# Macaron block: FP4 feed-forward halves around causal multi-head attention

A Trainium2 kernel in raw Bass, and a series of changes to it. Each change is traced through the code, then its result is given.

The kernel normalises chunks of 512 tokens, runs a half-step gated feed-forward, causal attention over 16 heads, and a second half-step feed-forward. Packed 4-bit weights arrive by DMA; VectorE's `decode` turns them into fp16 code words, GPSIMD's `decoded` multiplies them by their scales, TensorE transposes them, and ScalarE and VectorE split each weight into a high and a low fp16 part. The list `first` interleaves weight preparation with the first chunk's 32 gate and up products, and `the_order` lays out the remaining work; the compute engines walk the same lists. Engines are ordered only by named semaphores: `s_code`, `s_vals`, `s_wt`, `s_wh` and `s_wl` pass a weight down the line, while `s_dve` and `s_pool` count steps inside VectorE and GPSIMD through `own` and `step[0]`.

## The inputs

The reference program's inputs, by name, type and shape:

~~~text
L0_attn_x: float32 [1, 2048, 256]
L0_attn_w_project: float32 [768, 256]
L0_attn_w_out: float32 [256, 256]
L0_ffn_gate_W_packed: int32 [2048, 128]
L0_ffn_gate_scales: float32 [2048, 8]
L0_ffn_up_W_packed: int32 [2048, 128]
L0_ffn_up_scales: float32 [2048, 8]
L0_ffn_down_W_packed: int32 [256, 1024]
L0_ffn_down_scales: float32 [256, 64]
~~~

## The kernel

This version passes the check below. Parts that the changes do not touch are left out, as marked.

~~~python
import concourse.bass as bass
from concourse import mybir
from contextlib import ExitStack
def macaron_block(nc, x, w_project, w_out, gate_packed, gate_scales, up_packed, up_scales,
                  down_packed, down_scales, out):
    f32, f16, i32, u8 = mybir.dt.float32, mybir.dt.float16, mybir.dt.int32, mybir.dt.uint8
    ALU, ACT, AX = mybir.AluOpType, mybir.ActivationFunctionType, mybir.AxisListType
    P = 128
    T, D = x.shape[1], x.shape[2]
    F = gate_packed.shape[0]
    BLK = D // gate_scales.shape[1]
    HEADS, HD = 16, D // 16
    TT = T // P
    CT = 512
    NCH = T // CT
    TPC = CT // P
    NT = F // P
    KT = D // P
    NJ = NT // 2
    EPS = 1e-5
    GH = 4
    NG = HEADS // GH
    NPAIR = HEADS // 2
    BIG = 30000.0
    MSCALE = 256.0
    MSCALE_PAIR = 0x5C005C00
    EXP_SCALE = float(HD) ** -0.5
    X_POW, W_POW, P_POW, V_POW = 11, 12, 14, 6
    I_POW = -8
    FP4_POW = 14
    ctx = ExitStack()
    with ctx:
        def sb(name, shape, dt):
            return ctx.enter_context(nc.sbuf_tensor(name, shape, dt))
        def sem(name):
            return ctx.enter_context(nc.semaphore(name))
        xres = sb("xres", [P, TT * D], f32)
        xT = [sb(f"xT{k}", [P, 2, KT, CT], f16) for k in range(2)]
        wg = sb("wg", [P, 2, KT, F], f16)
        wu = sb("wu", [P, 2, KT, F], f16)
        wd = sb("wd", [P, NT, 2 * D], f16)
        wp = sb("wp", [P, 2, KT, 3 * D], f16)
        wo = sb("wo", [P, KT, 2 * D], f16)
        v1 = sb("v1", [P, TT, HEADS, HD + 1], f32)
        ident = sb("ident", [P, P], f32)
# ... lines 46 to 96 left out
        qk_dram = nc.dram_tensor("qk_split", [2, 4, P, T], f16, kind="Internal").ap()
        ps = ctx.enter_context(nc.psum_tensor("ps", [P, 8 * 512], f32))
        def bank(b, n=512, at=0):
            return ps[:, 512 * b + at:512 * b + at + n]
        s_scales, s_down_in = sem("scales_in"), sem("down_packed_in")
        s_packed = [[sem(f"{m}_packed_in{q}") for q in range(4)] for m in ("gate", "up")]
        s_proj_in, s_out_in = sem("proj_in"), sem("w_out_in")
        s_x = [sem(f"x_in{k}") for k in range(NCH)]
        s_x_back = sem("x_in0_back")
        s_yn_first, s_xt_first, s_xh_first = sem("first_normalised"), sem("first_half_transposed"), sem("first_half_high")
        s_const = sem("constants")
        s_pool = sem("pool_step")
        s_dve = sem("dve_step")
        s_amax, s_amax_rows = sem("amax"), sem("amax_in_rows")
        s_amax_diag, s_amax_all = sem("amax_on_diagonal"), sem("amax_on_all_partitions")
# ... lines 112 to 119 left out
        s_gelu, s_prod = sem("gelu_done"), sem("product_done")
        s_ihigh, s_inter = sem("inter_high"), sem("inter_ready")
        s_down_done, s_half, s_resid = sem("down_products"), sem("residual_half"), sem("residual_done")
        s_qkh = sem("qk_high")
        s_qk_out, s_ones = sem("qk_in_dram"), sem("key_ones")
        s_kstack = [sem(f"key_stacks_in{k}") for k in range(NCH)]
        s_qstack = [sem(f"query_stacks_in{k}") for k in range(NCH)]
        s_slot, s_slot_read = sem("slot_written"), sem("slot_read")
        s_mneg = sem("maxima_ready")
        s_mdma = [sem("max_rows_in0"), sem("max_rows_in1")]
        s_score, s_p, s_pv, s_o = sem("scores"), sem("probs"), sem("pv_done"), sem("o_read")
        s_store = sem("stored")
        block = ctx.enter_context(nc.Block())
        NPIECE = 4
        pieces = [(m, q) for q in range(NPIECE) for m in range(2)] + [(2, q) for q in range(NPIECE)]
        groups = [(("gate", "up", "down")[m], 2 * q + a) for m, q in pieces for a in range(2)] + \
                 [("proj", j) for j in range(3)] + [("out", 0)]
        W_BANKS = 3
        GROUP_AT = (0, 0, 1, 1, 3, 4, 6, 6, 11, 12, 13, 13, 16, 18, 18, 21, 22, 24, 26, 26, 28, 29, 29, 31, 31, 31)
        DECODE_AT = (0, 0, 1, 3, 6, 10, 13, 14, 20, 23)
        OTHER_AT = {10: ("statistics", 0), 12: ("statistics", 1), 14: ("statistics", 2), 16: ("statistics", 3),
                    18: ("widest", 0), 19: ("normalise", 1), 20: ("widest rows", 2), 22: ("widest everywhere", 2),
                    24: ("powers", 2)}
        first = []
        products = [("gate", 0), ("gate", 1)]
        for n in range(NT):
            products += [("up", n)] + ([("gate", n + 2)] if n + 2 < NT else [])
        for i, product in enumerate(products):
            first.append(product)
            first += [("decode", 2 + p) for p, k in enumerate(DECODE_AT) if k == i]
            first += [("weights", 2 + p) for p, k in enumerate(GROUP_AT) if k == i]
            if i in OTHER_AT:
                first.append(OTHER_AT[i])
        steps = [(NG * c + g, c, g, j) for c in range(NCH) for g in range(NG) for j in range(TPC * (c + 1))]
        first_step = {}
        for t, (n, _, _, _) in enumerate(steps):
            first_step.setdefault(n, t)
        NGRP = NG * NCH
        MAIN = [("ffn", 1), ("ffn", 2), ("attention", 0), ("ffn", 3), ("attention", 1), ("ffn", 4), ("attention", 2),
                ("ffn", 5), ("attention", 3), ("ffn", 6), ("ffn", 7)]
        JOBS = [(0, "x"), (1, "x"), (0, "ffn"), (2, "x"), (1, "ffn"), (3, "x"), (2, "ffn"), (0, "attention"),
                (3, "ffn"), (1, "attention"), (2, "attention"), (3, "attention")]
        INPUT_JOB = [0, 1, 3, 5, 7, 9, 10, 11]
        SLOTTED = ("max", "rows", "o", "split", "project", "transpose", "qk", "v")
        def max_units(c, g):
            return [(TPC * c + q, hp, CT * part, min(CT, P * (TPC * c + q + 1) - CT * part), part)
                    for q in range(TPC) for part in range(c + 1) for hp in range(2)]
        def the_order():
            order = []
            pe, act, dve, pool = 0.0, 0.0, 0.0, 0.0
            mode, solo, turn, ring = None, True, 0, 0
            bank_end, end = [0.0] * 8, {("transpose", 1): 0.0}
            gelu_end, prod_end, inter_end, exp_end = {}, {}, {}, []
            pv_next, pv_in_bank = 0, 0.0
            LAG = 0.35
            FFN_UNITS = 36
            chain, project_in = [], []
            todo = []
            for n in range(NGRP):
                todo += [("max", n, u) for u in max_units(n // NG, n % NG)] + [("negate", n, None), ("rows", n, None)]
            todo.reverse()
            COST = {"rows": (0.1, 0.35), "o": (0.25, 1.0), "split": (0.3, 1.15), "project": (0.8, 1.2),
                    "transpose": (1.0, 1.25), "qk": (2.6, 1.3), "v": (2.6, 1.25)}
            def run(kind, cost, ready=0.0):
                nonlocal pe, mode
                pe = max(pe, ready) + (0.1 if kind != mode else 0.0) + cost
                mode = kind
            def banks_of(kind):
                if solo:
                    return ((4, 5), (6, 7))[turn]
                return tuple(5 + (ring + k) % 3 for k in range(2 if kind == "max" else 1))
            def cost_of(item):
                kind, n, u = item
                return 0.03 + u[3] / 2400 + 0.07 * (u[4] == n // NG) if kind == "max" else COST[kind][0]
            def start_of(item):
                kind, n, u = item
                if kind in ("negate", "statistics"):
                    return 0.0
                ready = {"max": ("stacks", n // NG), "rows": ("negate", n), "o": ("copy", NG * (n // TPC) + NG - 1),
                         "split": ("o", n), "project": ("split", n), "transpose": ("normal", n)}.get(kind)
                if kind in ("qk", "v"):
                    ready = ("transpose", 2 + 2 * n)
                return max([end.get(ready, 1e9)] + [bank_end[b] for b in banks_of(kind)])
            def put(item):
                nonlocal pe, act, dve, pool, turn, ring
                kind, n, u = item
                if kind == "negate":
                    dve = end[kind, n] = max(dve, pe) + 1.1
                    order.append(item + (None,))
                    return
                if kind == "statistics":
                    dve = max(dve, pe) + 2.2
                    pool = end["normal", n] = max(pool, dve) + 4.5
# ... lines 213 to 239 left out
            def fill_ffn():
                done = 0
                while done < 2:
                    for queue in (chain, project_in, todo):
                        if queue and start_of(queue[-1]) <= pe + 0.05 and (queue[-1][0] != "max" or dve <= pe + 2.0):
                            done += queue[-1][0] not in ("negate", "statistics", "rows")
                            put(queue.pop())
                            break
                    else:
                        return
# ... lines 250 to 295 left out
            def pv():
                nonlocal pe, act, pv_next, pv_in_bank
                n, c, g, j = steps[pv_next]
                w, last = CT - max(0, P * (j - TPC * c)), j == TPC * (c + 1) - 1
                ready = max(exp_end[2 * pv_next + 1], max(pv_in_bank, bank_end[4]) if j == 0 else 0.0)
                run("columns", 0.03 + 4 * w / 2400, ready)
                order.append(("pv", pv_next, last, None))
                if last:
                    act = end["copy", n] = pv_in_bank = max(act, pe + LAG) + 0.62
                pv_next += 1
# ... lines 306 to 318 left out
            def fill_attention(until, credit):
                while todo:
                    item = todo[-1]
                    start, late = start_of(item), 0.9 if credit >= 1 else 0.0
                    if item[0] == "negate" or start <= pe + max(0.05, late) and \
                            max(start, pe) + cost_of(item) <= until + late:
                        credit -= item[0] == "max"
                        put(todo.pop())
                    else:
                        break
                return credit
            def attention(c):
# ... lines 331 to 334 left out
                for n in range(NG * c, NG * c + NG):
# ... lines 336 to 339 left out
                    for t in range(first_step[n], last_step):
                        j = steps[t][3]
                        w = CT - max(0, P * (j - TPC * c))
                        for hp in range(2):
# ... lines 344 to 350 left out
                            credit = fill_attention(bank_end[2 - b], credit + pace(n, (t, hp)))
                while pv_next < last_step:
                    pv()
                for kind, q in (("o", 0), ("o", 1), ("split", 0), ("o", 2), ("split", 1), ("project", 0), ("o", 3),
                                ("split", 2), ("project", 1), ("split", 3), ("project", 2), ("project", 3)):
                    chain.append((kind, TPC * c + q, None))
                chain.reverse()
            for kind, k in MAIN:
# ... lines 359 to 363 left out
        def in_two(kind, at):
            return kind == "max" and at not in ((4, 5), (6, 7))
        freed_at, place, reads, latest = [], {}, 0, {}
        for kind, n, u, at in slots:
            freed_at.append(max(latest.get(b, 0) for b in at))
            for k, b in enumerate(at):
                latest[b] = reads + (k + 1 if in_two(kind, at) else 1)
            reads += 2 if in_two(kind, at) else 1
            if kind != "max":
                place[kind, n] = reads
        before, seen = [], {"pairs": 0, "groups": 0, "downs": TPC, "slots": 0, "low": 0, "projected": 0}
        for kind, n, u, at in order:
            before.append(dict(seen))
            if kind == "scores":
                seen["pairs"] += 1
            elif kind == "pv" and u:
                seen["groups"] += 1
            elif kind == "down" and u[1] == 3:
                seen["downs"] += 1
            elif kind in SLOTTED:
                seen["slots"] += 1
                if 4 in at:
                    seen["low"] = sum(2 if in_two(x[0], x[3]) else 1 for x in slots[:seen["slots"]])
                if kind == "project":
                    seen["projected"] = seen["slots"]
        def load_packed(queue, m, q):
            dst, src = ((gate_nat, gate_packed), (up_nat, up_packed))[m]
            load_low_bytes_on_top(queue, dst[:, 512 * q:512 * q + 512], src, q, s_packed[m][q])
        def load_low_bytes_on_top(queue, dst, src, q, landed):
            row = 4 * dst.shape[1]
            to, flat = dst.bitcast(u8), src.rearrange("n c -> (n c)").bitcast(u8)
            if q:
                queue.dma_start(to, flat[P * row * q - 3:P * row * (q + 1) - 3].rearrange("(p b) -> p b", b=row))                     .then_inc(landed, 16)
                return
            queue.dma_start(to[1:P, :], flat[row - 3:P * row - 3].rearrange("(p b) -> p b", b=row))                 .then_inc(landed, 16)
            queue.wait_ge(s_pool, 1)
            queue.dma_start(to[0:1, 3:row], flat[0:row - 3].rearrange("(p b) -> p b", p=1)).then_inc(landed, 16)
        def load_scales(queue, dst, src):
            queue.dma_start(dst[:, :, :].rearrange("p (q r) b -> p q (r b)", r=TPC),
                            src.rearrange("(q p r) b -> p q (r b)", p=P, r=TPC)).then_inc(s_scales, 16)
        def load_x(queue, c, tiles, landed):
            queue.dma_start(xres[:, TPC * D * c + D * tiles.start:TPC * D * c + D * tiles.stop]
                            .rearrange("p (n d) -> p n d", d=D),
                            x[0, CT * c + P * tiles.start:CT * c + P * tiles.stop, :]
                            .rearrange("(n p) d -> p n d", p=P)).then_inc(landed, 16)
        ones_row = half_sum[0:3, 0, 0:P]
        @block.sync
        def _(sp):
            load_scales(sp, sg, gate_scales)
            load_packed(sp, 0, 0)
            load_x(sp, 0, slice(2, TPC), s_x_back)
            for q in range(1, NPIECE):
                load_packed(sp, 0, q)
            for k in range(KT):
                load_low_bytes_on_top(sp, down_nat[:, 1024 * k:1024 * k + 1024], down_packed, k, s_down_in)
            sp.dma_start(proj_nat.rearrange("p (m d) -> p m d", d=D),
                         w_project.rearrange("(m p) d -> p m d", p=P)).then_inc(s_proj_in, 16)
            sp.dma_start(out_nat.rearrange("p (m d) -> p m d", d=D),
                         w_out.rearrange("(m p) d -> p m d", p=P)).then_inc(s_out_in, 16)
            for k in range(1, NCH):
                load_x(sp, k, slice(0, TPC), s_x[k])
            def stack_source(c, m0, half, part):
                return qk_dram[part, m0:m0 + 2, :, CT * c:CT * (c + 1)]\
                    .rearrange("m (p a d) t -> a d (m p) t", a=2, d=HD)[half]
            def spread(c):
                cols = slice(CT * c, CT * (c + 1))
                sp.wait_ge(s_slot_read, place["qk", c])
                sp.dma_start(qk_dram[:, :, :, cols].rearrange("s m p t -> p s m t"), qk_flat).then_inc(s_qk_out, 16)
                if c == 0:
                    sp.wait_ge(s_ones, 6)
                sp.wait_ge(s_qk_out, 16 * (c + 1))
                for half in range(2):
                    for row in range(3):
                        r = 64 * half + HD * row
                        sp.dma_start(kreg[r:r + HD, :, cols],
                                     stack_source(c, 2, half, (0, 0, 1)[row])).then_inc(s_kstack[c], 16)
                if c >= 2:
                    sp.wait_ge(s_score, 2 * first_step[NG * (c - 1)])
                for half in range(2):
                    for row in range(3):
                        r = 64 * half + HD * row
                        sp.dma_start(qreg[c % 2][r:r + HD, :, :],
                                     stack_source(c, 0, half, (0, 1, 0)[row])).then_inc(s_qstack[c], 16)
            def load_maxima(n):
                c, g = n // NG, n % NG
                sp.wait_ge(s_slot_read, place["rows", n])
                for a in range(2):
                    r = 64 * a + 3 * HD
                    dst = qreg[c % 2][r:r + 2, 2 * g:2 * g + 2, :].rearrange("r a t -> r (a t)")
                    sp.dma_start(dst.rearrange("r (k q) -> r k q", q=P),
                                 m_rows[16 * a:16 * a + 16, n % 2, :]).then_inc(s_mdma[n % 2], 16)
            def store(c):
                sp.wait_ge(s_resid, 1 + TPC * (NCH + c + 1))
                sp.dma_start(out[0, CT * c:CT * (c + 1), :].rearrange("(n p) d -> p n d", p=P),
                             xres[:, TPC * D * c:TPC * D * (c + 1)].rearrange("p (n d) -> p n d", d=D))\
                  .then_inc(s_store, 16)
            for kind, n, u, at in order:
                if kind == "v":
                    spread(n)
                elif kind == "rows":
                    load_maxima(n)
                elif kind == "down" and n >= NCH and u == (TPC - 1, 3):
                    store(n - NCH)
            sp.wait_ge(s_store, 16 * NCH)
        def normalise(pool, own, job, chunk):
            pool.wait_ge(s_stats, job + 1)
            own(pool.tensor_scalar(neg_mean[:, :], mv[:, :, 0], -1.0, None, ALU.mult))
            own(pool.tensor_scalar(rstd[:, :], mv[:, :, 1], EPS, 2.0 ** (-2 * X_POW), ALU.add, ALU.mult))
            own(pool.tensor_tensor(rstd[:, :], rstd[:, :], minus_half[:, :], ALU.pow))
            if not job:
                pool.sem_inc(s_rstd, 1)
                return
            if job < 3:
                pool.wait_ge(s_xt, job)
            else:
                pool.wait_ge(s_slot, written["transpose", job - 1])
            for n in range(TPC):
                last = pool.tensor_scalar(yn[:, n, :], xres[:, D * (TPC * chunk + n):D * (TPC * chunk + n + 1)],
                                          neg_mean[:, n:n + 1], rstd[:, n:n + 1], ALU.add, ALU.mult)
            last.then_inc(s_yn, 1)
        @block.gpsimd
        def _(pool):
            step = [0]
            def own(ins):
                ins.then_inc(s_pool, 1)
                step[0] += 1
                pool.wait_ge(s_pool, step[0])
            own(pool.memset(kflat[0:1, 0:6144].rearrange("p (m c) -> p m c", m=3)[:, :, 0:1], 0))
            own(pool.memset(ones_row, 1.0))
            own(pool.memset(ident[:, :], 0.0))
            pool.affine_select(out=ident[:, :], in_=ident[:, :], compare_op=ALU.not_equal, fill=1.0,
                               base=0, pattern=[[-1, P]], channel_multiplier=1).then_inc(s_const, 1)
            own(pool.memset(minus_half[:, :], -0.5))
            own(pool.memset(ident16[:, :], 0.0))
            own(pool.affine_select(out=ident16[:, :], in_=ident16[:, :], compare_op=ALU.not_equal, fill=1.0,
                                   base=0, pattern=[[-1, P]], channel_multiplier=1))
            pool.wait_ge(s_scales, 48)
            def decoded(n):
                m, q = pieces[n]
                pool.wait_ge(s_code, n + 1)
                if n >= 4:
                    pool.wait_ge(s_wt, 2 * (n - 4) + 2)
                rows = 4 if m < 2 else KT
                codes = [c.bitcast(f16).rearrange("p (r j two) -> p r j two", r=rows, two=2)[:, :, :, 1]
                         for c in code_pair[n % 2]]
                scales = (sg[:, 4 * q:4 * q + 4, :], su[:, 4 * q:4 * q + 4, :], sd[:, :, 16 * q:16 * q + 16])[m]
                for k in range(2):
                    dst = vals[n % 4].rearrange("p (r k j) -> p r k j", r=rows, k=2)[:, :, k, :]\
                        .rearrange("p r (b e) -> p r b e", e=BLK // 2)
                    last = pool.tensor_tensor(
                        dst, codes[k].rearrange("p r (b e) -> p r b e", e=BLK // 2),
                        scales.unsqueeze(3).to_broadcast(list(dst.shape)), ALU.mult)
                last.then_inc(s_vals, 1)
            decoded(0)
            normalise(pool, own, 0, 0)
            decoded(1)
            for kind, n in first:
                if kind == "decode":
                    decoded(n)
                elif kind == "up":
                    pool.wait_ge(s_ihigh, n + 1)
                    pool.tensor_tensor(inter[:, 1, n, :], prod_ring[:, n % 3, :], inter[:, 0, n, :],
                                       ALU.subtract).then_inc(s_inter, 1)
                elif kind == "normalise":
                    normalise(pool, own, n, JOBS[n][0])
            pool.wait_ge(s_wt, len(groups))
            H = P // 2
            v_half, k_quarter = TT * HEADS * (HD + 1) // 2, NPAIR * T // 2 // 4
            def constants(k):
                if k < 2:
                    pool.memset(v_flat[:, v_half * k:v_half * k + v_half], 1.0).then_inc(s_ones, 1)
                elif k < 6:
                    pool.memset(kflat[:, k_quarter * (k - 2):k_quarter * (k - 1)], MSCALE_PAIR).then_inc(s_ones, 1)
                    if k == 5:
                        pool.memset(tri_a[:, :, :], -BIG)
                        pool.memset(tri_b[:, :, :], -BIG)
                        own(pool.memset(big_id[:, :], 0.0))
                elif k < 8:
# ... lines 542 to 546 left out
                    for u in range(2):
                        pool.affine_select(out=tri_a[rows, u, :], in_=tri_a[rows, u, :], compare_op=ALU.is_gt, fill=0.0,
                                           base=H * u, pattern=[[-1, P]], channel_multiplier=1)
                        last = pool.affine_select(out=tri_b[rows, u, :], in_=tri_b[rows, u, :], compare_op=ALU.is_gt,
                                                  fill=0.0, base=-H * u, pattern=[[1, P]], channel_multiplier=-1)
                    last.then_inc(s_const, 1)
                    pool.wait_ge(s_const, 2 + a)
            for (kind, n, u, at), had in zip(order, before):
                if kind == "statistics":
# ... lines 556 to 565 left out
        def w_bank(k):
            return bank(4 + k % W_BANKS)
        def group_banks(k):
            kind, j = groups[k]
            src = w_bank(k).rearrange("p (k n) -> p k n", k=KT)
            if kind in ("gate", "up", "proj"):
                w = {"gate": wg, "up": wu, "proj": wp}[kind]
                return src, [w[:, s, :, 256 * j:256 * j + 256] for s in range(2)]
            w, a = (wd, 2 * j) if kind == "down" else (wo, 0)
            return src, [w[:, a:a + 2, D * s:D * s + D] for s in range(2)]
        MATRIX = ("gate", "up", "down", "proj", "out")
        def factor(k):
            m = MATRIX.index(groups[k][0])
            return mul_w[:, m:m + 1]
        def down_bank(n):
            return bank(n)
        HALF = CT // 2
        XT_BANKS = [bank(6 + h).rearrange("p (k t) -> p k t", k=KT) for h in range(2)]
        def copy_o(act, n, t):
            c, g = n // NG, n % NG
            if g == 0:
                act.wait_ge(s_qk_out, 16 * min(c + 2, NCH))
                if c:
                    act.wait_ge(s_slot, written["o", TPC * c - 1])
            act.wait_ge(s_pv, t)
            act.activation(oT[:, g, :], bank(4), ACT.Copy).then_inc(s_o, 1)
        @block.scalar
        def _(act):
# ... lines 594 to 596 left out
            for q in range(NPIECE):
                load_packed(act, 1, q)
            act.wait_ge(s_const, 1)
            act.activation(gelu_ring[:, 2, 0:1], ident[:, 0:1], ACT.Gelu_apprx_tanh)
            act.sem_inc(s_gelu, 1)
            def weights_high(k):
                src, (high, _) = group_banks(k)
                act.wait_ge(s_wt, k + 1)
                act.wait_ge(s_scaled, 1 if groups[k][0] in MATRIX[:3] else 2)
                act.activation(high, src, ACT.Copy, scale=factor(k)).then_inc(s_wh, 1)
            def x_high_half(half):
                act.activation(xT[0][:, 0, :, HALF * half:HALF * half + HALF], XT_BANKS[half], ACT.Copy)\
                   .then_inc(s_xh if half else s_xh_first, 1)
            def first_chunk():
# ... lines 611 to 624 left out
                x_high_half(1)
            def high(cc, n, projected=0):
                k = cc * NT + n
                act.wait_ge(s_prod, k + 2)
                if n == 0:
                    act.wait_ge(s_down_done, 1 + TPC * cc)
                if n == NT - 2 and projected:
                    act.wait_ge(s_slot, projected)
                act.activation(inter[:, 0, n, :], prod_ring[:, n % 3, :], ACT.Copy).then_inc(s_ihigh, 1)
# ... lines 634 to 682 left out
        def _(dve):
            step = [0]
            def own(ins):
                ins.then_inc(s_dve, 1)
                step[0] += 1
                dve.wait_ge(s_dve, step[0])
            dve.sem_inc(s_prod, 1)
            dve.sem_inc(s_resid, 1)
            dve.wait_ge(s_scales, 48)
            for k, s in enumerate((sg, su, sd)):
                last = dve.tensor_reduce(amax[:, k:k + 1], s[:, :, :].rearrange("p a b -> p (a b)"), AX.X,
                                         ALU.max, apply_absolute_value=True)
            last.then_inc(s_amax, 1)
            def statistics(chunk, n):
                dve.bn_stats(stats[:, n, :], xres[:, bass.ds(chunk * (TPC * D) + n * D, D)]).then_inc(s_dve, 1)
            def aggregate():
                for n in range(TPC):
                    last = dve.bn_aggr(mv[:, n, :], stats[:, n, :])
                last.then_inc(s_stats, 1)
            def weights_low(k):
                src, (high, low) = group_banks(k)
                dve.wait_ge(s_wh, k + 1)
                dve.scalar_tensor_tensor(out=low, in0=src, scalar=factor(k), in1=high, op0=ALU.mult,
                                         op1=ALU.subtract).then_inc(s_wl, 1)
            def decode(n):
                m, q = pieces[n]
                if m < 2:
                    dve.wait_ge(s_packed[m][q], 16 if q else 32)
                elif q == 0:
                    dve.wait_ge(s_down_in, 48)
                nat = (gate_nat, up_nat, down_nat)[m]
                if m < 2:
                    w = nat[:, 512 * q:512 * q + 512]
                else:
                    w = nat.rearrange("p (k c) -> p k c", k=KT)[:, :, 256 * q:256 * q + 256]
                def like(t):
                    return t if m < 2 else t.rearrange("p (k c) -> p k c", k=KT)
                if n >= 2:
                    dve.wait_ge(s_vals, n - 1)
                low, high = code_pair[n % 2]
                dve.tensor_scalar(like(low), w, 4, 3, ALU.logical_shift_left, ALU.arith_shift_right).then_inc(s_dve, 1)
                dve.tensor_scalar(like(high), w, 3, -0x72000000, ALU.arith_shift_right, ALU.bitwise_and)
                step[0] += 1
                dve.wait_ge(s_dve, step[0])
                last = dve.tensor_scalar(low, low, -0x72000000, None, ALU.bitwise_and)
                last.then_inc(s_code, 1)
            def amax_on_diagonal(turn, count):
                dve.wait_ge(s_amax_rows, turn)
                own(dve.tensor_reduce(amax_top[0:count, :], bank(7, P)[0:count, :], AX.X, ALU.max))
                dve.tensor_tensor(amax_diag[0:count, 0:count], ident[0:count, 0:count],
                                  amax_top[0:count, 0:1].to_broadcast([count, count]), ALU.mult)\
                   .then_inc(s_amax_diag, 1)
            def powers(turn, cols, power):
                dve.wait_ge(s_amax_all, turn)
                r, i = pow_r[:, cols], pow_i[:, cols]
                own(dve.tensor_scalar(r, bank(7, cols.stop - cols.start, P), 2.0 ** -60, None, ALU.max))
                own(dve.tensor_scalar(r.bitcast(i32), r.bitcast(i32), 0x7F800000, None, ALU.bitwise_and))
                own(dve.tensor_scalar(i.bitcast(i32), r.bitcast(i32), -1.0, float(254 << 23), ALU.mult, ALU.add))
                own(dve.tensor_scalar(mul_w[:, cols], i, 2.0 ** power, None, ALU.mult))
            decode(0)
            dve.wait_ge(s_const, 1)
            amax_on_diagonal(1, 3)
            dve.wait_ge(s_x[0], 16)
            for n in range(TPC):
                if n == 2:
                    dve.wait_ge(s_x_back, 16)
                statistics(0, n)
            step[0] += TPC
            dve.wait_ge(s_dve, step[0])
            aggregate()
            powers(1, slice(0, 3), W_POW + FP4_POW)
            dve.sem_inc(s_scaled, 1)
            dve.wait_ge(s_rstd, 1)
            for n in range(TPC):
                dve.tensor_scalar(yn[:, n, :], xres[:, D * n:D * n + D], neg_mean[:, n:n + 1],
                                  rstd[:, n:n + 1], ALU.add, ALU.mult).then_inc(s_yn_first if n < TPC - 1 else s_yn, 1)
            dve.tensor_scalar(kappa[:, :], pow_i[:, 0:1], 2.0 ** (I_POW - X_POW - W_POW), None, ALU.mult)
            dve.tensor_scalar(gelu_in[:, :], pow_r[:, 0:1], 2.0 ** (-X_POW - W_POW), None, ALU.mult)
            def x_low_half(half):
                t = slice(HALF * half, HALF * half + HALF)
                last = dve.tensor_tensor(xT[0][:, 1, :, t], XT_BANKS[half], xT[0][:, 0, :, t], ALU.subtract)
                if half:
                    last.then_inc(s_xl, 1)
# ... lines 766 to 771 left out
            weights_low(1)
            own(dve.tensor_scalar(tmp1[:, :], pow_r[:, 0:1], pow_r[:, 1:2], 0.5 * 2.0 ** (-I_POW - W_POW),
                                  ALU.mult, ALU.mult))
            own(dve.tensor_scalar(s_down[:, :], tmp1[:, :], pow_r[:, 2:3], None, ALU.mult))
            def projections_amax():
                dve.wait_ge(s_proj_in, 16)
                dve.tensor_reduce(amax[:, 3:4], proj_nat, AX.X, ALU.max, apply_absolute_value=True)
                dve.wait_ge(s_out_in, 16)
                dve.tensor_reduce(amax[:, 4:5], out_nat, AX.X, ALU.max,
                                  apply_absolute_value=True).then_inc(s_amax, 1)
            def projections_powers():
                powers(2, slice(3, 5), P_POW)
                dve.tensor_scalar(s_qk[:, :], pow_r[:, 3:4], 2.0 ** (-X_POW - P_POW), None, ALU.mult)
                dve.tensor_scalar(s_out[:, :], pow_r[:, 3:4], pow_r[:, 4:5], 2.0 ** (-V_POW - P_POW),
                                  ALU.mult, ALU.mult).then_inc(s_scaled, 1)
            def product(cc, n):
                k = cc * NT + n
                if n >= 3:
                    dve.wait_ge(s_inter, k - 2)
                dve.wait_ge(s_up, k + 1)
                dve.wait_ge(s_gelu, k + 2)
                dve.scalar_tensor_tensor(out=prod_ring[:, n % 3, :], in0=bank(2 + n % 2), scalar=kappa[:, 0:1],
                                         in1=gelu_ring[:, n % 3, :], op0=ALU.mult, op1=ALU.mult).then_inc(s_prod, 1)
            def residual(cc, n):
                k, row = cc * TPC + n, D * (TPC * (cc % NCH) + n)
                dve.wait_ge(s_down_done, k + 2)
                dst = xres[:, row:row + D]
                dve.scalar_tensor_tensor(out=half_sum[:, n % 2, :], in0=down_bank(n)[:, D:2 * D],
                                         scalar=s_down[:, 0:1], in1=dst, op0=ALU.mult, op1=ALU.add).then_inc(s_half, 1)
                dve.wait_ge(s_half, k + 1)
                dve.scalar_tensor_tensor(out=dst, in0=down_bank(n)[:, 0:D], scalar=s_down[:, 0:1],
                                         in1=half_sum[:, n % 2, :], op0=ALU.mult, op1=ALU.add).then_inc(s_resid, 1)
            def first_chunk():
                for kind, n in first:
# ... lines 806 to 811 left out
                    elif kind == "statistics":
# ... lines 813 to 817 left out
                        if n == TPC - 1:
                            dve.wait_ge(s_dve, step[0])
                            aggregate()
                    elif kind == "widest":
# ... lines 822 to 837 left out
            def maxima(kind, n, unit, at, had):
                c, r = n // NG, n % 2
                if kind == "statistics":
# ... lines 841 to 848 left out
                    step[0] += TPC
                    dve.wait_ge(s_dve, step[0])
                    aggregate()
                    return
# ... lines 853 to 897 left out
                elif kind == "v":
# ... lines 899 to 901 left out
                    dve.tensor_scalar(heads, ps[:, 512 * at[0]:512 * at[0] + 1024].rearrange("p (k e) -> p k e", e=HD),
                                      2.0 ** (V_POW - X_POW - P_POW), None, ALU.mult).then_inc(s_slot_read, 1)
                elif kind == "rows":
                    if n >= 2:
# ... lines 906 to 928 left out
        def _(pe):
            pe.sem_inc(s_down_done, 1)
            pe.wait_ge(s_const, 1)
            def transpose_weights(k):
                kind, j = groups[k]
# ... lines 934 to 960 left out
            def transpose_x(n):
                v = yn[:, n, :].rearrange("p (j k) -> p j k", k=KT)
                for kt in range(KT):
                    last = pe.transpose(XT_BANKS[n // 2][:, kt, P * (n % 2):P * (n % 2) + P], v[:, :, kt], ident[:, :])
                return last
            def three_passes(dst, w, cols, buf=0):
                for kt in range(KT):
                    pe.matmul(dst, w[:, 0, kt, cols], xT[buf][:, 0, kt, :], start=(kt == 0), stop=False)
                    pe.matmul(dst, w[:, 0, kt, cols], xT[buf][:, 1, kt, :], start=False, stop=False)
                    last = pe.matmul(dst, w[:, 1, kt, cols], xT[buf][:, 0, kt, :], start=False, stop=(kt == KT - 1))
                return last
            def gate(cc, n):
                k = cc * NT + n
                if n >= 2:
                    pe.wait_ge(s_gelu, k)
                elif cc:
                    pe.wait_ge(s_resid, 1 + TPC * (cc - 1) + n + 1)
                three_passes(bank(n % 2), wg, slice(P * n, P * n + P)).then_inc(s_gate, 1)
            def up(cc, n):
                k = cc * NT + n
                if n >= 2:
                    pe.wait_ge(s_prod, k)
                elif cc:
                    pe.wait_ge(s_resid, 1 + TPC * (cc - 1) + n + 3)
                three_passes(bank(2 + n % 2), wu, slice(P * n, P * n + P)).then_inc(s_up, 1)
# ... lines 986 to 998 left out
            def first_chunk():
# ... lines 1000 to 1014 left out
                for m in range(TPC):
                    if m == 2:
                        pe.wait_ge(s_wl, len(groups))
                        pe.wait_ge(s_yn, 2)
                        for n in range(TPC):
# ... lines 1020 to 1023 left out
            def amax_rows(turn, cols):
                pe.wait_ge(s_amax, turn)
                pe.transpose(bank(7, P)[0:cols.stop - cols.start, :], amax[:, cols], ident[:, :]).then_inc(s_amax_rows, 1)
            def amax_everywhere(turn, count):
                pe.wait_ge(s_amax_diag, turn)
                pe.matmul(bank(7, count, P), ones_row[0:count, :], amax_diag[0:count, 0:count], start=True, stop=True)\
                  .then_inc(s_amax_all, 1)
# ... lines 1031 to 1044 left out
            pe.wait_ge(s_xl, 2)
            pe.wait_ge(s_wl, len(groups))
            slot = [0]
            def planned(kind, n, unit, at, had):
# ... lines 1049 to 1053 left out
                if kind == "o":
                    i, q = n // TPC, n % TPC
                    pe.wait_ge(s_o, NG * (i + 1))
                    for g in range(NG):
                        last = pe.transpose(bank(at[0], P, P * g), oT[:, g, P * q:P * q + P], ident[:, :])
# ... lines 1059 to 1091 left out
                else:
                    i, hp, k0, w, part = unit
                    if g == 0 and unit[0:3] == (TPC * c, 0, 0):
                        pe.wait_ge(s_kstack[c], 16 * 6)
                        pe.wait_ge(s_qstack[c], 16 * 6)
                        if c == 0:
                            pe.wait_ge(s_const, 3)
                    pair = 2 * g + hp
                    q0, diag = P * (i - TPC * c), P * i - k0
# ... lines 1101 to 1108 left out
            def masked(dst, tri):
                for u in range(2):
                    for a in range(2):
                        rows = slice(64 * a, 64 * a + 64)
                        last = pe.matmul(dst[a][:, 64 * u:64 * u + 64], tri[rows, u, :], big_id[rows, :],
                                         start=False, stop=u == 1)
                return last
# ... lines 1116 to 1132 left out
            def weighted_values(t, had):
                n, c, g, j = steps[t]
                q0 = max(0, P * (j - TPC * c))
                if j == 0:
                    if n:
                        pe.wait_ge(s_o, n)
                    pe.wait_ge(s_slot_read, had["low"])
                    pe.wait_ge(s_slot_read, place["v", c])
                for h in range(GH):
# ... lines 1142 to 1146 left out
            for (kind, n, u, at), had in zip(order, before):
                if kind == "gate":
                    if u == 0:
                        if n > 1:
                            pe.wait_ge(s_slot_read, place["transpose", INPUT_JOB[n]])
                        if had["pairs"]:
                            pe.wait_ge(s_p, had["pairs"])
                    gate(n, u)
                elif kind == "up":
# ... lines 1156 to 1164 left out
_INS = ["L0_attn_x", "L0_attn_w_project", "L0_attn_w_out", "L0_ffn_gate_W_packed", "L0_ffn_gate_scales",
        "L0_ffn_up_W_packed", "L0_ffn_up_scales", "L0_ffn_down_W_packed", "L0_ffn_down_scales"]
def kernel(**inputs):
# ... lines 1168 to 1173 left out
    for name in _INS:
        a = _np.ascontiguousarray(inputs[name])
        arrays[f"in_{name}"] = a
        args.append(nc.dram_tensor(f"in_{name}", a.shape, _mybir.dt.from_np(a.dtype), kind="ExternalInput").ap())
    shape = inputs["L0_attn_x"].shape
    args.append(nc.dram_tensor("out_x", shape, _mybir.dt.float32, kind="ExternalOutput").ap())
# ... lines 1180 to 1183 left out
~~~

## The check

Each version is built for the chip and then run in the instruction-level simulator with its race detector on. The run must end, and the outputs must be finite and agree with the reference within bounds. A version can fail by a data race (a PSUM bank conflict among them), a semaphore race, a deadlock, NaN or inf, wrong values, a read of memory that it has not written, or a refusal by the build. The simulator fills memory that was never written with NaN and refuses most reads of bytes that still belong to an earlier tile.

## Change 1, to the kernel above

~~~diff
--- before.py
+++ after.py
@@ -720,11 +720,11 @@
                 if n >= 2:
                     dve.wait_ge(s_vals, n - 1)
                 low, high = code_pair[n % 2]
-                dve.tensor_scalar(like(low), w, 4, 3, ALU.logical_shift_left, ALU.arith_shift_right).then_inc(s_dve, 1)
-                dve.tensor_scalar(like(high), w, 3, -0x72000000, ALU.arith_shift_right, ALU.bitwise_and)
+                own(dve.tensor_scalar(like(low), w, 4, 3, ALU.logical_shift_left, ALU.arith_shift_right))
+                dve.tensor_scalar(low, low, -0x72000000, None, ALU.bitwise_and).then_inc(s_dve, 1)
+                last = dve.tensor_scalar(like(high), w, 3, -0x72000000, ALU.arith_shift_right, ALU.bitwise_and)
                 step[0] += 1
                 dve.wait_ge(s_dve, step[0])
-                last = dve.tensor_scalar(low, low, -0x72000000, None, ALU.bitwise_and)
                 last.then_inc(s_code, 1)
             def amax_on_diagonal(turn, count):
                 dve.wait_ge(s_amax_rows, turn)
~~~

In decode, the change runs the shift into low under own, masks low in place next, writes high last, and moves the s_code increment to the write of high. Two things are to be checked: whether both the masked low and high are complete when s_code lets decoded read code_pair, and whether step[0] equals the number of s_dve increments at every wait.

`own(...)` around the shift adds one to `s_dve` and one to `step[0]` and then waits, so the shift has landed before the mask reads `low` in place. The write of `high` follows the mask, and `last` names that write, so `last.then_inc(s_code, 1)` belongs to it although the call stands behind the wait. The Trainium skill's PSUM page states that VectorE's queue is strict FIFO. The kernel uses that order elsewhere: one `s_amax` increment on the third reduction stands for all three. `decoded(n)` waits for `s_code` at n + 1, one increment per piece, so it finds the masked `low` and `high` complete. `s_vals` at n - 1 still guards the reuse of `code_pair[n % 2]`.

Per piece, `s_dve` rises by two, from the shift and the mask. `step[0]` rises by two, once in `own` and once in `step[0] += 1`; the write of `high` adds to neither. The first wait stands for the shift and the second for the mask. Both counters leave `decode` having grown equally, so later waits on `step[0]` keep their meaning.

Verdict: it passes the check.

Result: the version passed the check.

## Change 2, to the kernel above

~~~diff
--- before.py
+++ after.py
@@ -3,7 +3,7 @@
 from contextlib import ExitStack
 def macaron_block(nc, x, w_project, w_out, gate_packed, gate_scales, up_packed, up_scales,
                   down_packed, down_scales, out):
-    f32, f16, i32, u8 = mybir.dt.float32, mybir.dt.float16, mybir.dt.int32, mybir.dt.uint8
+    f32, f16, i32 = mybir.dt.float32, mybir.dt.float16, mybir.dt.int32
     ALU, ACT, AX = mybir.AluOpType, mybir.ActivationFunctionType, mybir.AxisListType
     P = 128
     T, D = x.shape[1], x.shape[2]
@@ -388,16 +388,8 @@
                     seen["projected"] = seen["slots"]
         def load_packed(queue, m, q):
             dst, src = ((gate_nat, gate_packed), (up_nat, up_packed))[m]
-            load_low_bytes_on_top(queue, dst[:, 512 * q:512 * q + 512], src, q, s_packed[m][q])
-        def load_low_bytes_on_top(queue, dst, src, q, landed):
-            row = 4 * dst.shape[1]
-            to, flat = dst.bitcast(u8), src.rearrange("n c -> (n c)").bitcast(u8)
-            if q:
-                queue.dma_start(to, flat[P * row * q - 3:P * row * (q + 1) - 3].rearrange("(p b) -> p b", b=row))                     .then_inc(landed, 16)
-                return
-            queue.dma_start(to[1:P, :], flat[row - 3:P * row - 3].rearrange("(p b) -> p b", b=row))                 .then_inc(landed, 16)
-            queue.wait_ge(s_pool, 1)
-            queue.dma_start(to[0:1, 3:row], flat[0:row - 3].rearrange("(p b) -> p b", p=1)).then_inc(landed, 16)
+            queue.dma_start(dst[:, 512 * q:512 * q + 512],
+                            src.rearrange("(q p r) c -> q p (r c)", p=P, r=TPC)[q]).then_inc(s_packed[m][q], 16)
         def load_scales(queue, dst, src):
             queue.dma_start(dst[:, :, :].rearrange("p (q r) b -> p q (r b)", r=TPC),
                             src.rearrange("(q p r) b -> p q (r b)", p=P, r=TPC)).then_inc(s_scales, 16)
@@ -414,8 +406,8 @@
             load_x(sp, 0, slice(2, TPC), s_x_back)
             for q in range(1, NPIECE):
                 load_packed(sp, 0, q)
-            for k in range(KT):
-                load_low_bytes_on_top(sp, down_nat[:, 1024 * k:1024 * k + 1024], down_packed, k, s_down_in)
+            sp.dma_start(down_nat.rearrange("p (k c) -> p k c", k=KT),
+                         down_packed.rearrange("(k p) c -> p k c", p=P)).then_inc(s_down_in, 16)
             sp.dma_start(proj_nat.rearrange("p (m d) -> p m d", d=D),
                          w_project.rearrange("(m p) d -> p m d", p=P)).then_inc(s_proj_in, 16)
             sp.dma_start(out_nat.rearrange("p (m d) -> p m d", d=D),
@@ -488,7 +480,6 @@
                 ins.then_inc(s_pool, 1)
                 step[0] += 1
                 pool.wait_ge(s_pool, step[0])
-            own(pool.memset(kflat[0:1, 0:6144].rearrange("p (m c) -> p m c", m=3)[:, :, 0:1], 0))
             own(pool.memset(ones_row, 1.0))
             own(pool.memset(ident[:, :], 0.0))
             pool.affine_select(out=ident[:, :], in_=ident[:, :], compare_op=ALU.not_equal, fill=1.0,
@@ -707,9 +698,9 @@
             def decode(n):
                 m, q = pieces[n]
                 if m < 2:
-                    dve.wait_ge(s_packed[m][q], 16 if q else 32)
+                    dve.wait_ge(s_packed[m][q], 16)
                 elif q == 0:
-                    dve.wait_ge(s_down_in, 48)
+                    dve.wait_ge(s_down_in, 16)
                 nat = (gate_nat, up_nat, down_nat)[m]
                 if m < 2:
                     w = nat[:, 512 * q:512 * q + 512]
@@ -719,12 +710,14 @@
                     return t if m < 2 else t.rearrange("p (k c) -> p k c", k=KT)
                 if n >= 2:
                     dve.wait_ge(s_vals, n - 1)
-                low, high = code_pair[n % 2]
-                dve.tensor_scalar(like(low), w, 4, 3, ALU.logical_shift_left, ALU.arith_shift_right).then_inc(s_dve, 1)
-                dve.tensor_scalar(like(high), w, 3, -0x72000000, ALU.arith_shift_right, ALU.bitwise_and)
-                step[0] += 1
-                dve.wait_ge(s_dve, step[0])
-                last = dve.tensor_scalar(low, low, -0x72000000, None, ALU.bitwise_and)
+                for k in range(2):
+                    dve.tensor_scalar(like(code_pair[n % 2][k]), w, 28 - 4 * k, 3, ALU.logical_shift_left,
+                                      ALU.arith_shift_right).then_inc(s_dve, 1)
+                for k in range(2):
+                    step[0] += 1
+                    dve.wait_ge(s_dve, step[0])
+                    c = code_pair[n % 2][k]
+                    last = dve.tensor_scalar(c, c, -0x72000000, None, ALU.bitwise_and)
                 last.then_inc(s_code, 1)
             def amax_on_diagonal(turn, count):
                 dve.wait_ge(s_amax_rows, turn)
~~~

The change loads packed weights with plain word-aligned DMAs, drops the kflat memset and the u8 name, and has decode shift and mask both codes of a pair. Two things are to be checked: whether shifts by 28 - 4 * k put each code on the bits that the -0x72000000 mask keeps, and whether 16 on s_packed and s_down_in covers every DMA that decode depends on.

The old loader put byte 4i of the source on top of word i, and `decode` took both codes from bits 24 to 31, so the codes live in a source word's low byte. Now words land unshifted. For k = 0 a left shift of 28 moves bits 0-3 to 28-31; for k = 1 a shift of 24 moves bits 4-7 there. The arithmetic shift by 3 leaves the sign at 31 and puts the other three bits at 27-25. The mask -0x72000000 is 0x8E000000, exactly bits 31, 27, 26 and 25. Two shifts raise `s_dve` by two, and each mask first adds one to `step[0]` and waits, so each in-place read follows its shift.

`load_packed` issues one DMA per (m, q) on its own semaphore, so 16 is all of it. One DMA fills both halves of `down_nat`; its 16 is awaited at q == 0, ahead of the other down pieces on VectorE. Each DMA writes whole rows of all 128 partitions, so no byte needs the dropped memset. `own` counts its own steps, and the loader's `wait_ge(s_pool, 1)` and its use of `u8` left with it.

Verdict: it passes the check.

Result: the version passed the check.

## Change 3, on top of change 1

~~~diff
--- before.py
+++ after.py
@@ -488,7 +488,6 @@
                 ins.then_inc(s_pool, 1)
                 step[0] += 1
                 pool.wait_ge(s_pool, step[0])
-            own(pool.memset(kflat[0:1, 0:6144].rearrange("p (m c) -> p m c", m=3)[:, :, 0:1], 0))
             own(pool.memset(ones_row, 1.0))
             own(pool.memset(ident[:, :], 0.0))
             pool.affine_select(out=ident[:, :], in_=ident[:, :], compare_op=ALU.not_equal, fill=1.0,
~~~

The change removes the memset of three kflat elements that was the first own step on gpsimd, so the memset of ones_row becomes that step. Two things are to be checked: whether the leading three bytes of partition 0, which the q == 0 loads skip, are written before decode reads them, and whether wait_ge(s_pool, 1) still orders what those loads need.

For q == 0 the loader writes `to[1:P, :]` and `to[0:1, 3:row]`, so bytes 0 to 2 of partition 0 come from neither DMA. Of the printed lines, only the removed memset wrote them ahead of `decode`: columns 0, 2048 and 4096 of `kflat` in partition 0 are the leading words of the gate, up and down buffers. The other printed memsets of `kflat`, in `constants`, come after `pool.wait_ge(s_wt, len(groups))`, when every weight has been decoded.

`wait_ge(s_pool, 1)` is now met by the memset of `ones_row`. It does not hang, and the row 0 DMA has no earlier write left to follow, but it supplies none of the three bytes.

`decode(0)` waits for 32 on `s_packed[0][0]`, then its first `tensor_scalar` reads `gate_nat[:, 0:512]` as whole words. The first word of partition 0 has only its top byte written, so this reads unwritten memory; the up and down buffers would follow in later decodes. A chip would not be harmed: bits 0 to 23 end at bit 24 or below after the shifts for either code, outside the mask's bits 31 and 27-25.

Verdict: it reads memory that it has not written, or goes out of bounds.

Result: the version read memory that it had not written, or went out of bounds.

~~~text
RuntimeError: Attempt to read data for sbuf tensor kreg (id: 45) accessed memory that's partially uninitialized
~~~

## Change 4, on top of change 1

~~~diff
--- before.py
+++ after.py
@@ -707,9 +707,9 @@
             def decode(n):
                 m, q = pieces[n]
                 if m < 2:
-                    dve.wait_ge(s_packed[m][q], 16 if q else 32)
+                    dve.wait_ge(s_packed[m][q], 16)
                 elif q == 0:
-                    dve.wait_ge(s_down_in, 48)
+                    dve.wait_ge(s_down_in, 16)
                 nat = (gate_nat, up_nat, down_nat)[m]
                 if m < 2:
                     w = nat[:, 512 * q:512 * q + 512]
~~~

The change makes decode wait for 16 on s_packed[m][q] for every q, and for 16 on s_down_in, where it waited for 32 at q == 0 and for 48. Two things are to be checked: whether 16 on s_packed[m][0] means that all DMAs of that piece have landed, and whether 16 on s_down_in means that all of down_nat has landed.

At q == 0 `load_low_bytes_on_top` issues two DMAs, one for partitions 1 to 127 and one for partition 0, and both end in `.then_inc(landed, 16)`. `s_packed[m][0]` therefore ends at 32, while q = 1 to 3 have one DMA and end at 16. `decode(0)` now waits for 16 and then reads `gate_nat[:, 0:512]` on all 128 partitions.

The sync queue waits on `s_pool` between the two DMAs, but never for the first to land, so both can be in flight. The Trainium skill's DMA page says that two DMAs sharing one semaphore can fill each other's count. The value 16 thus names neither DMA, and this wait on the first gate piece can pass with part of the words still missing. That is the semaphore race, and on a chip `decode` could read stale weights.

`s_down_in` has the same fault: k = 0 adds 32 and k = 1 adds 16, 48 in all, so 16 does not cover `down_nat`. `s_packed[1][0]` shares it too. `decode(0)` is the first decode VectorE runs, so its wait meets the fault first.

Verdict: it fails with a semaphore race.

Result: the version failed with a semaphore race.

~~~text
SemaphoreRace: DVE (I-2802) waits for semaphore $102 gate_packed_in0 >= 16, which can be met by SP (I-53) (incremented it to 16) and also by SP (I-55) (incremented it to 32): on hardware the wait may pass after either.
~~~
